# A change to a kernel

A Trainium2 kernel in raw Bass for eight cores. Each change is traced through the code before it is run; then its result is given, and at the end why.

## The inputs

From the reference program:

~~~python
kernel_name = 'mk_decoder_postln_d2_seqx_r8_97d042'
~~~

The reference program's inputs, by name, type and shape, before any split over the cores:

~~~text
x: float32 [32, 100, 256]
ctx_512: float32 [32, 1444, 64]
L0_attn_Wq: float32 [256, 256]
L0_attn_bq: float32 [256]
L0_attn_Wk: float32 [256, 256]
L0_attn_bk: float32 [256]
L0_attn_Wv: float32 [256, 256]
L0_attn_bv: float32 [256]
L0_attn_Wo: float32 [256, 256]
L0_attn_bo: float32 [256]
L0_xattn_Wq: float32 [256, 256]
L0_xattn_Wkv_expand: float32 [512, 64]
L0_xattn_Wout: float32 [256, 256]
L0_ffn_W1: float32 [1024, 256]
L0_ffn_W2: float32 [256, 1024]
L1_attn_w_norm: float32 [256]
L1_attn_w_qkv: float32 [384, 256]
L1_attn_w_out: float32 [256, 256]
L1_xattn_Wq: float32 [2048, 256]
L1_xattn_w_kc_q: float32 [16, 128, 192]
L1_xattn_w_kc_kv: float32 [16, 128, 64]
L1_xattn_W_qr: float32 [16, 192, 64]
L1_xattn_W_kr: float32 [16, 64, 64]
L1_xattn_Wo: float32 [256, 2048]
L1_ffn_w_gate: float32 [1024, 256]
L1_ffn_w_up: float32 [1024, 256]
L1_ffn_w_down: float32 [256, 1024]
~~~

## The kernel

This version passes the check below. Parts that the changes do not touch are left out, as marked.

~~~python
from contextlib import ExitStack
import numpy as np
import concourse.bass as bass
from concourse import mybir
F32 = mybir.dt.float32
F16 = mybir.dt.float16
BF16 = mybir.dt.bfloat16
ALU = mybir.AluOpType
ACT = mybir.ActivationFunctionType
AX = mybir.AxisListType
P = 128
CORES = 8
BY_BATCH = ("x", "ctx_512")
SLOTS = 4
HALF = SLOTS // 2
D = 256
DC = D // P
FF = 1024
FC = FF // P
LAT = 64
H0, HD0 = 16, 16
H1, KV1, HD1 = 32, 8, 8
HX, KX, QX, RX = 16, 128, 192, 64
QH = QX // 2
NKEY = 1444
NCH = 12
KP = -(-NKEY // NCH)
LASTK = NKEY - (KP - 1) * NCH
EPS = 1e-5
MAGIC = 12582912.0
QMAX, QMIN = 32767.0, -32768.0
ACT_SCALE = 0.1
PART1 = 4 * HD1
NEG = -1.0e30
HPB = 4
VROWS = P // HPB
SUM_ROW = HD0
NPIECE = 3
UH = 4
UNITS = HX // UH
PAIRS = NCH // 2
CPIECE = NCH // NPIECE
FRONT = (["xT0", "qk0", "v0", "kv_x0", "out_a0", "ln1", "xT1", "q_x0"]
# ... lines 44 to 48 left out
LAG = 1
LONG_LAG = 3
GROW = "hid_a"
SHRINK = "quant_xT"
STARTS = [t for t, stage in enumerate(FRONT) if not isinstance(stage, tuple) or stage[2] == "turn" or stage[1:] == (0, "scores")]
GROUPS = [FRONT[lo:hi] for lo, hi in zip(STARTS, STARTS[1:] + [len(FRONT)])]
def group_of(stage):
    return next(g for g, group in enumerate(GROUPS) if stage in group)
def lag_of(g):
    grown = max(0, g - group_of(GROW) + 1)
    shrunk = max(0, g - group_of(SHRINK) + 1)
    return max(LAG, min(LONG_LAG, LAG + grown) - shrunk)
def front_order():
    taken = 0
    for g in range(len(GROUPS)):
        for stage in GROUPS[g]:
            for j in range(HALF):
                yield stage, j
        while taken < g + 1 - lag_of(g):
            for stage in GROUPS[taken]:
                for j in range(HALF, SLOTS):
                    yield stage, j
            taken += 1
LATE = [stage for group in GROUPS[len(GROUPS) - LAG:] for stage in group]
def chunk_keys(c):
    return KP if c < LASTK else KP - 1
def chunk_at(c):
    return c * KP if c < LASTK else LASTK * KP + (c - LASTK) * (KP - 1)
def shape_constants(T):
    ident = np.eye(P, dtype=np.float32)
    causal = np.where(np.tril(np.ones((T, T), bool)), 0.0, NEG).astype(np.float32)
    def heads_of_rows(width):
        return (np.arange(P)[:, None] // width == np.arange(P // width)[None, :]).astype(np.float32)
    def picked(hd):
        picks = np.zeros((P, HPB, hd + 1), np.float32)
        for h in range(HPB):
            for d in range(hd):
                picks[h * VROWS + d, h, d] = 1.0
            picks[h * VROWS + SUM_ROW, h, hd] = 1.0
        return picks
# ... lines 89 to 91 left out
    cos1 = np.tile(np.concatenate([c, c], 1), (1, H1 + KV1)).astype(np.float32)
    sin1 = np.tile(np.concatenate([-s, s], 1), (1, H1 + KV1)).astype(np.float32)
# ... lines 94 to 101 left out
def decoder_kernel(nc, a):
    B, T, _ = a["x"].shape
    assert B == SLOTS and T <= P and HPB * T <= 512
    UQ = UH * T
    HU = UQ // 2
    with ExitStack() as ctx:
        def sb(name, shape, dt=F32):
            return ctx.enter_context(nc.sbuf_tensor(name, shape, dt))
        sems = {}
        def sem(name):
            if name not in sems:
                sems[name] = ctx.enter_context(nc.semaphore(name))
            return sems[name]
        ident = sb("ident_sb", [P, P])
        ident_b = sb("ident_b", [P, P], BF16)
        ident_h = sb("ident_h", [P, P], F16)
        ident_m = sb("ident_m", [P, P], F16)
        ones = sb("ones", [P, P])
        mhalf = sb("mhalf", [P, 1])
        eps = sb("eps", [P, 1])
        per_d = sb("per_d", [P, 1])
        causal = sb("causal_sb", [T, T])
        mask = sb("mask", [T, HPB, T], BF16)
        rows0 = sb("rows0_sb", [P, P // HD0])
        rows1 = sb("rows1_sb", [P, P // PART1])
        picks0 = sb("picks0_sb", [P, HPB, HD0 + 1])
        picks1 = sb("picks1_sb", [P, HPB, HD1 + 1])
        cos1 = sb("cos1_sb", [T, (H1 + KV1) * HD1])
        sin1 = sb("sin1_sb", [T, (H1 + KV1) * HD1])
        cosx = sb("cosx_sb", [KP, NCH * LAT])
        sinx = sb("sinx_sb", [KP, NCH * LAT])
        w_a0_all = sb("a0_weights", [P, 4, DC, D])
        w_a0 = {k: w_a0_all[:, n] for n, k in enumerate(("Wq", "Wk", "Wv", "Wo"))}
        b_a0 = sb("a0_biases", [P, 3, DC])
# ... lines 136 to 142 left out
        NQKV = (H1 + 2 * KV1) * HD1
# ... lines 144 to 149 left out
        def per_slot(name, shape, dt=F32):
            return [sb(f"{name}{j}", shape, dt) for j in range(SLOTS)]
# ... lines 152 to 189 left out
        xstat = per_slot("xstat", [T, 16])
# ... lines 191 to 194 left out
        keyT_hi = [b.bitcast(F16)[:, 0:NKEY] for b in hid_room]
# ... lines 196 to 209 left out
        keyT_lo = [b[0:LAT + 1].bitcast(F16)[:, 0:NKEY] for b in low_room]
# ... lines 211 to 214 left out
        def part(rows, *shape):
            n = int(np.prod(shape))
            at = used[0]
            used[0] += n
            views = [r[0:rows, at:at + n] for r in room]
            if len(shape) == 2:
                views = [w.rearrange("p (a b) -> p a b", a=shape[0]) for w in views]
            return views
# ... lines 223 to 231 left out
        psum = ctx.enter_context(nc.psum_tensor("psum", [P, 8, 512], F32))
        SCORE = (0, 1)
        ACC = 2
        WORK = (3, 4, 5, 6, 7)
        LATE_BANKS = (5, 6, 7)
        front_bank = [psum[:, b, :] for b in (0, 5, 6, 7)]
        PVC = HPB * T
        def group_keys(j):
            return rot[j][:, H1 * HD1:].rearrange("t (g d) -> t g d", g=KV1).unsqueeze(2)\
                .broadcast_to([T, KV1, H1 // KV1, HD1])
# ... lines 242 to 256 left out
        ROTATE_AT = [FRONT[FRONT.index(first) + n] for first in (("x0", H0 // HPB - 1, "turn"), ("a1", 0, "turn"))
                     for n in range(4)]
        ROTATE_STEPS = range(6, 30, 3)
        ROUND_AT = "hid_b"
        PREP_FROM = "ln3"
        PREP_TO = "out_a1"
        PREP_SLOTS = (1, 3)
        prep_points = [(stage, j) for stage, j in front_order() if j in PREP_SLOTS
                       and FRONT.index(PREP_FROM) <= FRONT.index(stage) < FRONT.index(PREP_TO)]
        PREPARE = {prep_points[n * len(prep_points) // (3 * HX)]: n for n in range(3 * HX)}
        assert len(PREPARE) == 3 * HX
        def half_sem(name, j):
            return sem(f"{name}_{'ab'[j // HALF]}")
        def need(eng, name, j, r=0, R=1):
            eng.wait_ge(sem(name), j * R + r + 1)
        step_count = {"vector_step": 0, "pool_step": 0}
        def after_step(eng, name):
            step_count[name] += 1
            eng.wait_ge(sem(name), step_count[name])
        def need_round(eng, name, j, r, R):
            eng.wait_ge(half_sem(name, j), r * HALF + j % HALF + 1)
        FILL = {"ln3": 1, "normed": 2, "quant_x": 3, "quant_xT": 1, "qkv1": 1, "rope": 2, "low1": 2, "qT1": 1, "kT1": 1,
                "kT1_pause": 3, ("a1", 0, "scores"): 2, ("a1", 1, "scores"): 2, "quant_o": 3, "out_a1": 2}
        FILL_TURN, FILL_QUERY, FILL_MAX, FILL_ROW, FILL_CHUNK = 4, 4, 2, 4, 4
        EARLY_KEYS = {(("a1", 2 * n, "values"), SLOTS - 1): n for n in range(NPIECE)}
        EARLY_BANKS = (4,)
        def early_bank(n):
            return psum[:, EARLY_BANKS[n % len(EARLY_BANKS)], :]
        NORMS = ("ln1", "ln2", "ln3", "ln4")
        XNORMS = ("ln5", "final")
        def need_nth(eng, name, j, tag, tags):
            if tags is XNORMS:
                eng.wait_ge(sem(name), norm_order.index((tag, j, 0)) + 1)
            else:
                eng.wait_ge(half_sem(name, j), tags.index(tag) * HALF + j % HALF + 1)
        def norm_sem(name, j):
            return sem(name) if name.startswith("xnorm") else half_sem(name, j)
        NU = SLOTS * UNITS
        NPAIR = NU * PAIRS
        SUM_OPS = PAIRS
        def added(g):
            U, p = divmod(g, PAIRS)
            return U * SUM_OPS + max(p, 1)
        EARLY_HEADS = HX // 2 // UNITS * (UNITS - 1)
        MAXIMA = UH // 2 * NPIECE
        MAX_AT = (0, 1, 3, 4, MAXIMA, MAXIMA, MAXIMA)
        def maxima_of(U, lo, hi):
            return [("max", U, k) for k in range(lo, hi)]
        KEYS_AT = (2, 4, 5)
        FFN = [("gate", 0), ("up", 0), ("gate", 1), ("up", 1)]
        def between(U, p):
            uses = []
            j, u = divmod(U, UNITS)
            if U + 1 < NU:
                uses += [maxima_of(U + 1, k, k + 1) for k in range(MAX_AT[p], MAX_AT[p + 1])]
            if p == 4 and u == 0 and j > 0:
                uses.append([("out", j - 1, 0)])
            if u == 1 and j > 0 and p == 1:
                uses.append([("flip", j - 1, 0)])
            if u == 1 and 0 < j < SLOTS - 1 and 1 < p <= 1 + len(FFN):
                uses.append([(FFN[p - 2][0], j - 1, FFN[p - 2][1])])
            if u == 2 and 0 < j < SLOTS - 1 and p == 1:
                uses.append([("down", j - 1, 0)])
            if u == UNITS - 2 and p in KEYS_AT and j < SLOTS - 1:
                uses.append([("keys", j + 1, KEYS_AT.index(p))])
            if p == 0 and u == UNITS - 2 and j + 1 < SLOTS:
                uses.append([("turn", j + 1, 0)])
            return uses
        def unit_items(g):
            U, p = divmod(g, PAIRS)
            j, u = divmod(U, UNITS)
            uses = between(U, p)
            chunks = [("chunk", n, 0) for n in (2 * g + 2, 2 * g + 3) if n < NU * NCH]
            late = [("out_begin", j, 0)] if g == NPAIR - 2 else []
            if g in ROTATE_STEPS:
                late.append(("rotate", 0, HALF * 4 + ROTATE_STEPS.index(g)))
            everything = [use for group in uses for use in group]
            pairs = [("pair", g - 1, 0), ("pair", g, 0)] if p % 2 else []
            if p < PAIRS - 1:
                first, second, rest = uses[0] if uses else [], uses[1] if len(uses) > 1 else [], \
                    [use for group in uses[2:] for use in group]
                items = first + chunks + second if p == 0 else chunks[:1] + first + chunks[1:] + second + pairs
                items += [("sums", U - 1, 0)] if p == 3 and U >= 1 else []
                items += rest
                items += [("query", U + 2, 0)] if p == PAIRS - 2 and U + 2 < NU else []
                items += late
            else:
                items = [("row", U + 1, 0)] if U + 1 < NU else []
                items += pairs + chunks[:1] + [("context", U, 0)] + chunks[1:] + everything + late
            if (u, p) == (UNITS - 1, 0) and j < SLOTS - 1:
                items.append(("ones", j + 1, 0))
            if j > 0 and (u, p) in NORM_AT and (j < SLOTS - 1 or u == 0):
                items.append((NORM_AT[u, p], j - 1, 0))
            return items
        NORM_AT = {(0, 4): "ln5", (0, 5): "ln5_end", (2, 1): "final", (2, 3): "final_end"}
        def opening():
            late = [("front", j, stage) for stage in LATE for j in range(HALF, SLOTS)]
            ends = [("front_end", j, 0) for j in range(SLOTS)]
            return ends[:1] + [("turn", 0, 0)] + late + [("query", 0, 0)] + ends[1:] \
                + maxima_of(0, 0, MAXIMA) + [("row", 0, 0), ("query", 1, 0)] \
                + [("chunk", 0, 0), ("chunk", 1, 0)]
        def tail():
            i, j = SLOTS - 2, SLOTS - 1
            return [("sums", NU - 1, 0), ("gate", i, 0), ("up", i, 0), ("out", j, 0), ("ln5", j, 0), ("gate", i, 1),
                    ("up", i, 1), ("ln5_end", j, 0), ("flip", j, 0), ("down", i, 0), ("gate", j, 0), ("final", i, 0),
                    ("up", j, 0), ("final_end", i, 0), ("gate", j, 1), ("up", j, 1), ("down", j, 0), ("final", j, 0),
                    ("final_end", j, 0)]
        ITEMS = opening() + [x for g in range(NPAIR) for x in unit_items(g)] + tail()
        norm_order = [item for item in ITEMS if item[0] in XNORMS]
        USES = ("keys", "query", "max", "row", "sums", "out", "flip", "gate", "up", "down", "turn")
        numbers = {x: n for n, x in enumerate(x for x in ITEMS if x[0] in USES and x[:2] != ("turn", 0))}
        BY_ACT = ("row", "turn", "flip")
        act_count = {x: n + 1 for n, x in enumerate(x for x in numbers if x[0] in BY_ACT)}
        dve_count = {x: n + 1 for n, x in enumerate(x for x in numbers if x[0] not in BY_ACT)}
        def released(eng, item):
            if item in act_count:
                eng.wait_ge(sem("act_read"), act_count[item])
            else:
                eng.wait_ge(sem("dve_read"), dve_count[item])
        switch = ITEMS.index(("front_end", SLOTS - 1, 0))
        before, last_in, bank_of, first_use = {}, {}, {}, {}
        held = None
        FIRST_QUERY = ("query", 0, 0)
        before[FIRST_QUERY], first_use[FIRST_QUERY], bank_of[FIRST_QUERY] = [], [], SCORE[:1]
# ... lines 381 to 394 left out
        def work_bank(item):
            banks = bank_of[item]
            return psum[:, banks[0]:banks[-1] + 1, :] if len(banks) > 1 else psum[:, banks[0], :]
        @block.sync
        def _(sp):
            sp.dma_start(xf_room[:], a["x"].rearrange("b t d -> t b d")).then_inc(sem("x_in"), 16)
            sp.dma_start(ctx_head[:], a["ctx_512"][:, 0:T, :].rearrange("b t d -> t b d")).then_inc(sem("x_in"), 16)
            sp.dma_start(ident[:], a["ident"]).then_inc(sem("x_in"), 16)
            def load(pairs, name):
                for dst, src in pairs:
                    sp.dma_start(dst[:], src).then_inc(sem(name), 16)
            load(a0_loads, "a0_weights")
            load(table_loads, "tables")
            load(a1_loads, "a1_weights")
            load(x0_loads, "x0_weights")
            def load_head(h):
                i = h % 2
                if h >= 2:
                    sp.wait_ge(sem("head_weights_used"), h - 1)
                for dst, src in ((w128_h[i], a["head_w128"][h]), (w96_h[i], a["head_w96"][h]), (w64_h[i], a["head_w64"][h])):
                    sp.dma_start(dst, src).then_inc(sem(f"head_weights{i}"), 16)
            for h in range(2):
                load_head(h)
            load(f0_loads, "f0_weights")
            load(rotary_loads, "rotary")
            sp.wait_ge(sem("tables_set"), 1)
            full = (KP - 1) * NCH
            for j in range(SLOTS):
                sp.dma_start(ctx_tok[j][0:KP - 1, :, :], a["ctx_512"][j, 0:full, :].rearrange("(p c) d -> p c d", c=NCH))\
                    .then_inc(sem("ctx_in"), 16)
                sp.dma_start(ctx_tok[j][KP - 1:KP, 0:LASTK, :], a["ctx_512"][j, full:NKEY, :]
                             .rearrange("(p c) d -> p c d", c=LASTK)).then_inc(sem("ctx_in"), 16)
            for h in range(2, HX):
                load_head(h)
            for j in (HALF - 1, SLOTS - 1):
                need(sp, "out_f0", j)
            for dst, src in late_loads:
                sp.dma_start(dst, src).then_inc(sem("late_weights"), 16)
            for j in range(SLOTS):
                need(sp, "final", j)
                sp.dma_start(a["out"][j], y[j][:]).then_inc(sem("stored"), 16)
            sp.wait_ge(sem("stored"), 16 * B)
        @block.tensor
        def _(pe):
            def mm(out, lhsT, rhs, start=True, stop=True):
                return nc.tensor.matmul(out, lhsT, rhs, start=start, stop=stop)
            pe.wait_ge(sem("constants_set"), 1)
            pe.wait_ge(sem("x_in"), 48)
            filler = ones[:].bitcast(BF16)
            def fill(n):
                for _ in range(2 * n):
                    mm(psum[:, ACC, 0:2 * P], ident_b[:], filler)
# ... lines 447 to 468 left out
            def flip(out, src, dtype=F32):
                for c in range(DC):
                    last = nc.tensor.transpose(out[:, c * T:(c + 1) * T], src[:, c * P:(c + 1) * P],
                                               (ident if dtype == F32 else ident_b)[0:T, 0:T])
                return last
            def project(out, lhsT, rhs, chunks):
                for c in range(chunks):
                    last = mm(out, lhsT[:, c, :], rhs[:, c, :], c == 0, c == chunks - 1)
                return last
            def feature_major(out, w, src, cols):
                for n, m in enumerate(cols):
                    for c in range(DC):
                        last = mm(out[:, n * T:(n + 1) * T], w[:, c, m * P:(m + 1) * P], src[:, c, :],
                                  c == 0, c == DC - 1)
                return last
            def attention_round(j, stage):
                tag, r, half = stage
                heads, groups, hd, picks = (H0, H0, HD0, picks0) if tag == "x0" else (H1, KV1, HD1, picks1)
                R = heads // HPB
# ... lines 488 to 596 left out
            def project_heads(out, j, first, end):
                pe.wait_ge(sem("unit_out"), j * UNITS + end * UNITS // (HX // 2))
                for h in range(first, end):
                    last = mm(out[0:T, 0:D], ctxn[h // UH][:, h % UH * T:(h % UH + 1) * T], out_w[:, h, :],
                              h == 0, h == HX // 2 - 1)
                return last
            def turn_keys(out, j, k):
                for c in range(k * CPIECE, (k + 1) * CPIECE):
                    K, at = chunk_keys(c), chunk_at(c) - chunk_at(k * CPIECE)
                    last = nc.tensor.transpose(out[0:LAT, at:at + K], key[j][0:K, c, :], ident[0:K, 0:K])
                return last
            def early_keys(k):
                need(pe, "keys_rotated", 0)
                if k >= len(EARLY_BANKS):
                    pe.wait_ge(sem("early_low"), k - len(EARLY_BANKS) + 1)
                turn_keys(early_bank(k), 0, k).then_inc(sem("early_keys"), 1)
            def take(item):
                for last in before[item]:
                    released(pe, last)
                if any(b in LATE_BANKS for b in first_use[item]):
                    need(pe, "ln4", SLOTS - 1)
                return work_bank(item)
            def score_chunk(n):
                U, c = divmod(n, NCH)
                j = U // UNITS
                if c == 0:
                    need(pe, "key_ones", j)
                    pe.wait_ge(sem("q_again"), U + 1)
                    released(pe, ("row", U, 0))
                if n >= len(SCORE):
                    pe.wait_ge(sem("chunk_exp"), n - len(SCORE) + 1)
                K, at = chunk_keys(c), chunk_at(c)
                out = psum[0:K, SCORE[n % len(SCORE)], 0:UQ]
                mm(out, keyT_hi[j][:, at:at + K], q_hl[U % 2][:], True, False)
                mm(out, keyT_lo[j][:, at:at + K], q_hm[U % 2][:], False, True).then_inc(sem("chunk_scores"), 1)
            def value_pair(g):
                U, p = divmod(g, PAIRS)
                pe.wait_ge(sem("chunk_exp"), (2 * g + 2))
                if p == 0 and U >= 1:
                    pe.wait_ge(sem("context_copied"), U)
                for s in range(2):
                    c = 2 * p + s
                    K = chunk_keys(c)
                    for half in range(2):
                        last = mm(psum[half * LAT:(half + 1) * LAT, ACC, 0:HU], key[U // UNITS][0:K, c, :],
                                  prob[g % 4][0:K, s, half * HU:(half + 1) * HU], c == 0, c == NCH - 1)
                last.then_inc(sem("pairs_used"), 1)
            def walk(items):
                for item in items:
# ... lines 646 to 673 left out
                    elif what == "query":
                        j, u = divmod(i, UNITS)
                        if u < 2 and j == 0:
                            need(pe, "xT4_sb", j)
                        elif u < 2:
                            released(pe, ("turn", j, 0))
                        for pair in range(UH // 2):
                            h = u * UH + 2 * pair
                            for c in range(DC):
                                last = mm(out[:, pair * T:(pair + 1) * T],
                                          score_w[:, c, h:h + 2, :].rearrange("p h l -> p (h l)"),
                                          xTx[j][:, c, :], c == 0, c == DC - 1)
                        last.then_inc(sem("work_ready"), 1)
                        if i == 0:
                            fill(FILL_QUERY)
                    elif what == "max":
                        j = i // UNITS
                        if k == 0:
                            released(pe, ("query", i, 0))
                        heads, piece = k // NPIECE, k % NPIECE
                        lo, hi = chunk_at(piece * CPIECE), chunk_at((piece + 1) * CPIECE)
                        for s in range(2):
                            h = 2 * heads + s
                            last = mm(out[0:T, s, 0:hi - lo], q_hl[i % 2][:, h * T:(h + 1) * T], keyT_hi[j][:, lo:hi])
                        last.then_inc(sem("work_ready"), 1)
                        if i == 0:
                            fill(FILL_MAX)
                    elif what == "row":
                        pe.wait_ge(sem("umax"), (i + 1))
                        for h in range(UH):
                            last = mm(out[LAT:LAT + 1, h * T:(h + 1) * T], umax[:, h:h + 1], ident_m[0:T, 0:T])
                        last.then_inc(sem("work_ready"), 1)
                    elif what == "sums":
# ... lines 707 to 713 left out
                        for n, part_of in enumerate(parts):
                            K = KP if n < 2 else chunk_keys(NCH - 1)
# ... lines 716 to 736 left out
            for stage, j in front_order():
                if (stage, j) == (ROUND_AT, 0):
                    pe.wait_ge(sem("wabs"), 1)
                    mm(psum[:, 3, 0:2], ones[:], wstat[:, 0:2]).then_inc(sem("wabs_sum"), 1)
                front(j, stage)
                fill(FILL.get(stage, 0))
# ... lines 743 to 749 left out
        def _(act):
            def run(out, in_, func=ACT.Copy, **kw):
                return nc.scalar.activation(out, in_, func, **kw)
            def measure_weights():
                act.wait_ge(sem("a1_weights"), 16 * len(a1_loads))
                run(wtmp, w_qkv[:], ACT.Abs, accum_out=wstat[:, 0:1]).then_inc(sem("wabs_qkv"), 1)
                act.wait_ge(sem("wabs_qkv"), 1)
                run(wtmp[:, :, 0:D], w_out[:], ACT.Abs, accum_out=wstat[:, 1:2]).then_inc(sem("wabs"), 1)
            def prepare_head(n):
# ... lines 759 to 761 left out
                if third == 0:
                    act.wait_ge(sem("qrkr"), h + 1)
                    run(qrkr[i].rearrange("p c d -> p (c d)"), psum[0:QH, 1, 0:2 * LAT]).then_inc(sem("qrkr_sb"), 1)
                elif third == 1:
                    act.wait_ge(sem("cqk"), h + 1)
                    run(cqk[i], psum[:, 1, 2 * LAT:3 * LAT]).then_inc(sem("cqk_sb"), 1)
                else:
                    if h == 0:
                        act.wait_ge(sem("wround"), 6)
                    act.wait_ge(sem("head_weights_used"), h + 1)
                    run(out_w[at:at + LAT, h // UH * 2 + h % UH // 2, :], psum[at:at + LAT, 3, 0:D])
                    run(score_w[:, :, h, :], psum[:, 3, D:D + DC * LAT].rearrange("p (c d) -> p c d", c=DC))\
                        .then_inc(sem("head_stored"), 1)
            def two(src):
                return src[:, 0:DC * T].rearrange("p (c t) -> p c t", c=DC)
            def front(j, stage):
                bank = front_bank[j]
                if isinstance(stage, tuple):
# ... lines 780 to 784 left out
                    elif half != "scores":
                        need_round(act, tag + "_turned", j, r, R + 1)
                        if half == "turn":
                            run(probsT[j][:], bank[0:T, 0:HPB * T].rearrange("p (h t) -> p h t", h=HPB), ACT.Exp,
                                scale=hd ** -0.5).then_inc(half_sem(tag + "_exp", j), 1)
                        if r > 1:
                            need_round(act, tag + "_attn", j, r - 2, R)
# ... lines 792 to 807 left out
                elif stage == "kv_x0":
                    need(act, "kv_x0", j)
                    act.wait_ge(sem("tables_set"), 1)
                    run(kT0[j][:], two(bank)).then_inc(sem("kT0"), 1)
                    run(vaug[j][:, :, 0:HD0], bank[0:T, DC * T:DC * T + D].rearrange("p (h d) -> p h d", h=H0))\
# ... lines 813 to 824 left out
                elif stage in ("quant_xT", "quant_oT"):
                    need(act, stage, j)
                    run(quantT[j][:], two(bank.bitcast(BF16))).then_inc(sem(stage + "_sb"), 1)
                elif stage == "rope":
                    need(act, "rotated", j)
                    q = rot[j][:, 0:H1 * HD1].rearrange("t (h d) -> t h d", d=HD1)
                    for s in (0, 2):
                        run(qparts[j][:, :, s, :], q)
                    for s in (0, 1):
                        last = run(kparts[j][:, :, s, :].rearrange("t (g r) d -> t g r d", g=KV1), group_keys(j))
                    last.then_inc(sem("high1"), 1)
                elif stage == "qT1":
                    need(act, "qT1", j)
                    run(qpartsT[j][:], bank.bitcast(F16)[:, 0:H1 // HPB * T].rearrange("p (r t) -> p r t", t=T))\
                        .then_inc(sem("qT1_sb"), 1)
            def copy_keys(j, k, w):
                lo, hi = chunk_at(k * CPIECE), chunk_at((k + 1) * CPIECE)
                run(keyT_hi[j][0:LAT, lo:hi], w[0:LAT, 0:hi - lo])
                run(keyT_hi[j][LAT:P, lo:hi], w[0:LAT, 0:hi - lo]).then_inc(sem("key_again"), 1)
            def early_keys(k):
                need(act, "a1_v", 0)
                act.wait_ge(sem("early_keys"), k + 1)
                copy_keys(0, k, early_bank(k))
            def exp_chunk(n):
                g, s = divmod(n, 2)
                act.wait_ge(sem("chunk_scores"), (n + 1))
                if g >= 4:
                    act.wait_ge(sem("pairs_used"), (g - 3))
                    act.wait_ge(sem("prob_sum"), added(g - 4))
                K = chunk_keys(n % NCH)
                run(prob[g % 4][0:K, s, :], psum[0:K, SCORE[n % len(SCORE)], 0:UQ], ACT.Exp).then_inc(sem("chunk_exp"), 1)
            def walk(items):
                for item in items:
                    what, i, k = item
                    if what == "front":
                        front(i, k)
                    elif what == "chunk":
                        exp_chunk(i)
                    elif what == "context":
                        act.wait_ge(sem("pairs_used"), (i + 1) * PAIRS)
                        u = i % UNITS
                        run(ctxn[u // 2][:, u % 2 * HU:(u % 2 + 1) * HU], psum[:, ACC, 0:HU]).then_inc(sem("context_copied"), 1)
                    elif item == ("turn", 0, 0):
                        act.wait_ge(sem("xT4"), 1)
                        run(xTx[0][:], two(front_bank[0])).then_inc(sem("xT4_sb"), 1)
                    elif what in ("turn", "keys", "query", "flip", "gate", "row"):
                        act.wait_ge(sem("work_ready"), numbers[item] + 1)
                        w = work_bank(item)
                        if what == "turn":
                            run(xTx[i][:], two(w)).then_inc(sem("act_read"), 1)
                        elif what == "row":
                            run(q_hm[i % 2][LAT:LAT + 1, :], w[LAT:LAT + 1, 0:UQ]).then_inc(sem("act_read"), 1)
                        elif what == "keys":
                            copy_keys(i, k, w)
                        elif what == "query":
# ... lines 880 to 885 left out
                        else:
                            run(fhid[:, k, :], w[:, 0:HPB * T], ACT.Tanh, scale=0.5).then_inc(sem("tanh"), 1)
            for stage, j in front_order():
                if (stage, j) == (ROUND_AT, 0):
# ... lines 890 to 897 left out
        def _(dve):
            V = nc.vector
# ... lines 900 to 905 left out
            def round_weights():
# ... lines 907 to 911 left out
                V.reciprocal(wstat[:, 4:6], wstat[:, 2:4]).then_inc(sem("wscale"), 1)
                V.tensor_scalar(wstat[:, 6:8], wstat[:, 2:4], 1.0 / 127.0, None, ALU.mult).then_inc(sem("wscale"), 1)
                dve.wait_ge(sem("wscale"), 3)
                dve.wait_ge(sem("wabs"), 1)
                for n, (w, wi, width) in enumerate(((w_qkv, w_qkv_i, NQKV), (w_out, w_out_i, D))):
                    t = wtmp[:, :, 0:width]
                    V.tensor_scalar(t, w[:], wstat[:, 4 + n:5 + n], MAGIC, ALU.mult, ALU.add).then_inc(sem("wround"), 1)
                    dve.wait_ge(sem("wround"), 3 * n + 1)
                    V.tensor_scalar(t, t, MAGIC, -1.0, ALU.subtract, ALU.max).then_inc(sem("wround"), 1)
                    dve.wait_ge(sem("wround"), 3 * n + 2)
                    V.tensor_scalar(wi[:], t, 1.0, None, ALU.min).then_inc(sem("wround"), 1)
                    dve.wait_ge(sem("wround"), 3 * n + 3)
            def variance(j, tag, tags, name, t, st):
                V.bn_stats(st[:, 0:6], t[:]).then_inc(sem("vector_step"), 1)
                after_step(dve, "vector_step")
                V.bn_aggr(st[:, 6:8], st[:, 0:6]).then_inc(norm_sem(name + "_var", j), 1)
            def normalise(j, tag, tags, name, out, t, st):
                need_nth(dve, name + "_rstd", j, tag, tags)
                V.tensor_scalar(out[:], t[:], st[:, 6:7], st[:, 9:10], ALU.subtract, ALU.mult).then_inc(sem(tag), 1)
            def residual(j, ready, tag):
                need(dve, ready, j)
                V.tensor_tensor(xf[j][:], front_bank[j][0:T, 0:D], xf[j][:], ALU.add).then_inc(sem("vector_step"), 1)
                after_step(dve, "vector_step")
                variance(j, tag, NORMS, "norm", xf[j], stat[j])
            def attention_round(j, stage):
                tag, r, half = stage
                heads, hd = (H0, HD0) if tag == "x0" else (H1, HD1)
                R = heads // HPB
# ... lines 940 to 957 left out
            def quantise(pair, src, col, tag):
# ... lines 959 to 967 left out
                after_step(dve, "vector_step")
                V.tensor_scalar(both[:, :, 5:6], both[:, :, 4:5], 127.0, None, ALU.mult).then_inc(sem("vector_step"), 1)
                after_step(dve, "vector_step")
                for j in pair:
# ... lines 972 to 976 left out
            def front(j, stage):
# ... lines 978 to 984 left out
                elif stage == "v0":
                    need(dve, "v0", j)
                    need(dve, "phi", j)
                    for c in range(DC):
                        V.scalar_tensor_tensor(out=kv0[j][:, c, :], in0=bank[:, c * T:(c + 1) * T],
                                               scalar=b_a0[:, 2, c:c + 1], in1=reluq[j][:, 1, c, :],
                                               op0=ALU.add, op1=ALU.mult).then_inc(sem("phi_v"), 1)
                    need(dve, "phi_v", j, 1, 2)
                    for c in range(DC):
# ... lines 994 to 1034 left out
                elif stage == "rope":
                    need(dve, "rot_sin", j)
                    n = (H1 + KV1) * HD1
                    V.tensor_tensor(qkv[j][:, 0:n], qkv[j][:, 0:n], cos1[:], ALU.mult).then_inc(sem("vector_step"), 1)
                    after_step(dve, "vector_step")
                    V.tensor_tensor(rot[j][:], rot[j][:], qkv[j][:, 0:n], ALU.add).then_inc(sem("rotated"), 1)
# ... lines 1041 to 1055 left out
                elif stage == "out_a1":
                    need(dve, "out_a1", j)
                    V.scalar_tensor_tensor(out=xf[j][:], in0=bank[0:T, 0:D], scalar=stat[j][:, 11:12],
                                           in1=xf[j][:], op0=ALU.mult, op1=ALU.add).then_inc(sem("vector_step"), 1)
                    after_step(dve, "vector_step")
                    variance(j, "ln4", NORMS, "norm", xf[j], stat[j])
            def ones_row(j):
                V.memset(keyT_lo[j][LAT:LAT + 1, :], 1.0).then_inc(sem("key_ones"), 1)
            def lower_keys(j, k, w):
                dve.wait_ge(sem("key_again"), j * NPIECE + k + 1)
                lo, hi = chunk_at(k * CPIECE), chunk_at((k + 1) * CPIECE)
                return V.tensor_tensor(keyT_lo[j][0:LAT, lo:hi], w[0:LAT, 0:hi - lo], keyT_hi[j][0:LAT, lo:hi],
                                       ALU.subtract)
            def walk(items):
                for item in items:
                    what, i, k = item
                    if item in dve_count:
                        w = work_bank(item)
                        if what != "gate":
                            dve.wait_ge(sem("work_ready"), numbers[item] + 1)
                    if what == "front":
                        front(i, k)
                    elif what == "ones":
                        ones_row(i)
                    elif what == "front_end":
                        normalise(i, "ln4", NORMS, "norm", x[i], xf[i], stat[i])
                    elif what == "gate":
                        need(dve, "tanh", i, k, 2)
                        V.scalar_tensor_tensor(out=fhid[:, k, :], in0=fhid[:, k, :], scalar=1.0, in1=w[:, 0:HPB * T],
                                               op0=ALU.add, op1=ALU.mult).then_inc(sem("dve_read"), 1)
                    elif what == "up":
                        released(dve, ("gate", i, k))
                        V.scalar_tensor_tensor(out=fhid[:, k, :], in0=w[:, 0:HPB * T], scalar=0.5, in1=fhid[:, k, :],
                                               op0=ALU.mult, op1=ALU.mult)\
                            .then_inc(sem("dve_read"), 1)
                    elif what == "down":
# ... lines 1092 to 1111 left out
                    elif what == "sums":
                        if i >= 1:
                            dve.wait_ge(sem("unit_out"), i)
                        V.reciprocal(drec[:], w[:, 0:HU]).then_inc(sem("dve_read"), 1)
                        released(dve, item)
                        dve.wait_ge(sem("context_copied"), (i + 1))
                        u = i % UNITS
                        c = ctxn[u // 2][:, u % 2 * HU:(u % 2 + 1) * HU]
                        V.tensor_tensor(c, c, drec[:], ALU.mult).then_inc(sem("unit_out"), 1)
                    elif what == "out":
                        V.tensor_tensor(x[i][:], w[0:T, 0:D], x[i][:], ALU.add).then_inc(sem("dve_read"), 1)
                        released(dve, item)
                    elif what == "ln5":
                        variance(i, "ln5", XNORMS, "xnorm", x[i], xstat[i])
                    elif what == "ln5_end":
                        normalise(i, "ln5", XNORMS, "xnorm", y[i], x[i], xstat[i])
                    elif what == "final":
                        variance(i, "final", XNORMS, "xnorm", y[i], xstat[i])
                    elif what == "final_end":
                        normalise(i, "final", XNORMS, "xnorm", y[i], y[i], xstat[i])
            for stage, j in front_order():
                front(j, stage)
                if (stage, j) == (ROUND_AT, 0):
                    round_weights()
                if (stage, j) in EARLY_KEYS:
                    k = EARLY_KEYS[stage, j]
                    lower_keys(0, k, early_bank(k)).then_inc(sem("early_low"), 1)
                if (stage, j) == ("hid_a", SLOTS - 1):
                    ones_row(0)
            walk(ITEMS)
        @block.gpsimd
        def _(pool):
            G = nc.gpsimd
            G.memset(ones[:], 1.0)
            G.memset(mhalf[:], -0.5)
            G.memset(eps[:], EPS)
            G.memset(per_d[:], 1.0 / D).then_inc(sem("constants_set"), 1)
            for j in range(SLOTS):
                G.memset(vaug[j][:], 1.0)
                G.memset(qparts[j][:], 0.0)
                G.memset(kparts[j][:], 0.0)
            G.memset(ctx_room[:], 0.0).then_inc(sem("tables_set"), 1)
            pool.wait_ge(sem("tables"), 16 * len(table_loads))
            def root(j, tag, tags, name, st):
                need_nth(pool, name + "_var", j, tag, tags)
                G.tensor_tensor(st[:, 8:9], st[:, 7:8], eps[0:T, :], ALU.add).then_inc(sem("pool_step"), 1)
                after_step(pool, "pool_step")
                G.tensor_tensor(st[:, 9:10], st[:, 8:9], mhalf[0:T, :], ALU.pow).then_inc(norm_sem(name + "_rstd", j), 1)
            def block_keys(j, tag, r):
                heads, rows, blocks, keysT = (H0, rows0, kblock, kT0) if tag == "x0" else (H1, rows1, kblock1, kpartsT)
                per = rows.shape[1] // HPB
                if r >= 2:
                    need_round(pool, tag + "_scores", j, r - 2, heads // HPB)
                at = r % per * HPB
                G.tensor_tensor(blocks[j][:, r % 2, :, :],
                                keysT[j][:, r // per:r // per + 1, :].broadcast_to([P, HPB, T]),
                                rows[:, at:at + HPB].unsqueeze(2).broadcast_to([P, HPB, T]), ALU.mult)\
                    .then_inc(half_sem(tag + "_kblock", j), 1)
            def front(j, stage):
                if isinstance(stage, tuple):
                    tag, r, half = stage
                    if half == "scores" and r + 1 < (H0 if tag == "x0" else H1) // HPB:
                        block_keys(j, tag, r + 1)
                elif stage == "kv_x0":
                    need(pool, "kT0", j)
                    block_keys(j, "x0", 0)
                elif stage in ("out_a0", "out_x0", "out_f0", "out_a1"):
                    tag = {"out_a0": "ln1", "out_x0": "ln2", "out_f0": "ln3", "out_a1": "ln4"}[stage]
                    root(j, tag, NORMS, "norm", stat[j])
                elif stage == "normed":
                    need(pool, "squares", j)
                    G.tensor_tensor(stat[j][:, 12:13], stat[j][:, 10:11], per_d[0:T, :], ALU.mult)\
                        .then_inc(sem("pool_step"), 1)
                    after_step(pool, "pool_step")
                    G.tensor_tensor(stat[j][:, 14:15], stat[j][:, 12:13], eps[0:T, :], ALU.add)\
                        .then_inc(sem("pool_step"), 1)
                    after_step(pool, "pool_step")
                    G.tensor_tensor(stat[j][:, 13:14], stat[j][:, 14:15], mhalf[0:T, :], ALU.pow)\
                        .then_inc(sem("rms"), 1)
                elif stage == "qkv1":
                    need(pool, "qkv1_sb", j)
                    n = (H1 + KV1) * HD1
                    q3 = qkv[j][:, 0:n].rearrange("t (h d) -> t h d", d=HD1)
                    r3 = rot[j][:].rearrange("t (h d) -> t h d", d=HD1)
                    s3 = sin1[:].rearrange("t (h d) -> t h d", d=HD1)
                    half = HD1 // 2
                    G.tensor_tensor(r3[:, :, 0:half], q3[:, :, half:HD1], s3[:, :, 0:half], ALU.mult)
                    G.tensor_tensor(r3[:, :, half:HD1], q3[:, :, 0:half], s3[:, :, half:HD1], ALU.mult)\
                        .then_inc(sem("rot_sin"), 1)
                    G.tensor_copy(vaug[j][:, 0:KV1, 0:HD1], qkv[j][:, n:].rearrange("t (g d) -> t g d", g=KV1))\
                        .then_inc(sem("a1_v"), 1)
                elif stage == "kT1":
                    need(pool, "kT1_sb", j)
                    block_keys(j, "a1", 0)
            def rotate_keys(j, n):
                half = LAT // 2
                sx = sinx[:].rearrange("p (c d) -> p c d", c=NCH)
                if n == 0:
                    pool.wait_ge(sem("ctx_in"), 32 * SLOTS)
                    pool.wait_ge(sem("rotary"), 16 * len(rotary_loads))
                    if j > 0:
                        need(pool, "keys_rotated", j - 1)
# ... lines 1214 to 1217 left out
                elif n == 2:
                    need(pool, "keyrot", j)
                    G.tensor_tensor(ctx_tok[j][:], ctx_tok[j][:], cosx[:].rearrange("p (c d) -> p c d", c=NCH),
                                    ALU.mult).then_inc(sem("key_cos"), 1)
                else:
                    need(pool, "key_cos", j)
                    G.tensor_tensor(key[j][:], ctx_tok[j][:], keyrot[:], ALU.add).then_inc(sem("keys_rotated"), 1)
            def add_probabilities(g):
                U, p = divmod(g, PAIRS)
                if p == 0 or g == NPAIR - 1:
                    return
                pool.wait_ge(sem("chunk_exp"), (2 * g + 2))
                if g > 1:
                    pool.wait_ge(sem("prob_sum"), (U * SUM_OPS + p - 1))
                K = chunk_keys(2 * p)
                old = prob[(g - 1) % 4] if p == 1 else psums
                G.tensor_tensor(psums[0:K, :, :], old[0:K, :, :], prob[g % 4][0:K, :, :], ALU.add)\
                    .then_inc(sem("prob_sum"), 1)
                if p == PAIRS - 1:
                    pool.wait_ge(sem("prob_sum"), (U * SUM_OPS + p))
                    if U >= 1:
                        pool.wait_ge(sem("work_ready"), numbers[("sums", U - 1, 0)] + 1)
                    G.tensor_tensor(ptotal[0:KP, :], psums[0:KP, 0, :], psums[0:KP, 1, :], ALU.add)\
                        .then_inc(sem("prob_sum"), 1)
            def walk(items):
                for item in items:
                    what, i, k = item
                    if what == "front":
                        front(i, k)
                    elif what == "rotate":
                        rotate_keys(*pieces[k])
                    elif what == "pair":
                        add_probabilities(i)
                    elif what in ("ln5", "final"):
                        root(i, what, XNORMS, "xnorm", xstat[i])
# ... lines 1253 to 1258 left out
def kernel(**inputs):
# ... lines 1260 to 1262 left out
    T = v["x"].shape[1]
# ... lines 1264 to 1281 left out
    for name, arr in v.items():
# ... lines 1283 to 1286 left out
        args[name] = nc.dram_tensor(f"in_{name}", shape, mybir.dt.from_np(arr.dtype), kind="ExternalInput").ap()
    per_core = v["x"].shape[0] // CORES
    args["out"] = nc.dram_tensor("out_x", (per_core,) + v["x"].shape[1:], F32, kind="ExternalOutput").ap()
# ... lines 1290 to 1295 left out
~~~

## The check

Each version is built for the chip and then run in the instruction-level simulator with its race detector on. The run must end, and the outputs must be finite and agree with the reference within bounds. A version can fail by a data race, a semaphore race, a deadlock, NaN or inf, wrong values, a read of memory that it has not written, or a refusal by the build. The simulator fills memory that was never written with NaN and refuses most reads of bytes that still belong to an earlier tile.

## Change 1, to the kernel above

~~~diff
--- before.py
+++ after.py
@@ -120,6 +120,7 @@
         mhalf = sb("mhalf", [P, 1])
         eps = sb("eps", [P, 1])
         per_d = sb("per_d", [P, 1])
+        minus = sb("minus", [P, 1])
         causal = sb("causal_sb", [T, T])
         mask = sb("mask", [T, HPB, T], BF16)
         rows0 = sb("rows0_sb", [P, P // HD0])
@@ -302,15 +303,13 @@
         MAX_AT = (0, 1, 3, 4, MAXIMA, MAXIMA, MAXIMA)
         def maxima_of(U, lo, hi):
             return [("max", U, k) for k in range(lo, hi)]
-        KEYS_AT = (2, 4, 5)
+        KEYS_AT = (0, 2, 4)
         FFN = [("gate", 0), ("up", 0), ("gate", 1), ("up", 1)]
         def between(U, p):
             uses = []
             j, u = divmod(U, UNITS)
             if U + 1 < NU:
                 uses += [maxima_of(U + 1, k, k + 1) for k in range(MAX_AT[p], MAX_AT[p + 1])]
-            if p == 4 and u == 0 and j > 0:
-                uses.append([("out", j - 1, 0)])
             if u == 1 and j > 0 and p == 1:
                 uses.append([("flip", j - 1, 0)])
             if u == 1 and 0 < j < SLOTS - 1 and 1 < p <= 1 + len(FFN):
@@ -342,13 +341,12 @@
                 items += late
             else:
                 items = [("row", U + 1, 0)] if U + 1 < NU else []
+                items += [("out", j - 1, 0)] if u == 0 and j > 0 else []
                 items += pairs + chunks[:1] + [("context", U, 0)] + chunks[1:] + everything + late
-            if (u, p) == (UNITS - 1, 0) and j < SLOTS - 1:
-                items.append(("ones", j + 1, 0))
-            if j > 0 and (u, p) in NORM_AT and (j < SLOTS - 1 or u == 0):
+            if j > 0 and (u, p) in NORM_AT and (j < SLOTS - 1 or NORM_AT[u, p].startswith("ln5")):
                 items.append((NORM_AT[u, p], j - 1, 0))
             return items
-        NORM_AT = {(0, 4): "ln5", (0, 5): "ln5_end", (2, 1): "final", (2, 3): "final_end"}
+        NORM_AT = {(0, 5): "ln5", (1, 0): "ln5_end", (2, 2): "final", (2, 4): "final_end"}
         def opening():
             late = [("front", j, stage) for stage in LATE for j in range(HALF, SLOTS)]
             ends = [("front_end", j, 0) for j in range(SLOTS)]
@@ -430,7 +428,19 @@
                 need(sp, "out_f0", j)
             for dst, src in late_loads:
                 sp.dma_start(dst, src).then_inc(sem("late_weights"), 16)
+            def repeat_keys(j):
+                for k in range(NPIECE):
+                    sp.wait_ge(sem("key_again"), j * NPIECE + k + 1)
+                    lo, hi = chunk_at(k * CPIECE), chunk_at((k + 1) * CPIECE)
+                    sp.dma_start(keyT_hi[j][LAT:P, lo:hi], keyT_hi[j][0:LAT, lo:hi]).then_inc(sem("key_twice"), 16)
+            sp.wait_ge(sem("key_ones"), 1)
+            for j in range(1, SLOTS):
+                need_round(sp, "a1_scores", j, H1 // HPB - 1, H1 // HPB)
+                sp.dma_start(keyT_lo[j][LAT:LAT + 1, :], keyT_lo[0][LAT:LAT + 1, :]).then_inc(sem("ones_again"), 16)
+            repeat_keys(1)
             for j in range(SLOTS):
+                if j + 2 < SLOTS:
+                    repeat_keys(j + 2)
                 need(sp, "final", j)
                 sp.dma_start(a["out"][j], y[j][:]).then_inc(sem("stored"), 16)
             sp.wait_ge(sem("stored"), 16 * B)
@@ -620,7 +630,10 @@
                 U, c = divmod(n, NCH)
                 j = U // UNITS
                 if c == 0:
-                    need(pe, "key_ones", j)
+                    if j == 0:
+                        need(pe, "key_ones", j)
+                    else:
+                        pe.wait_ge(sem("ones_again"), 16 * (SLOTS - 1))
                     pe.wait_ge(sem("q_again"), U + 1)
                     released(pe, ("row", U, 0))
                 if n >= len(SCORE):
@@ -690,6 +703,8 @@
                         j = i // UNITS
                         if k == 0:
                             released(pe, ("query", i, 0))
+                            if i % UNITS == 0 and j > 0:
+                                pe.wait_ge(sem("key_twice"), 16 * NPIECE * j)
                         heads, piece = k // NPIECE, k % NPIECE
                         lo, hi = chunk_at(piece * CPIECE), chunk_at((piece + 1) * CPIECE)
                         for s in range(2):
@@ -839,6 +854,9 @@
                         .then_inc(sem("qT1_sb"), 1)
             def copy_keys(j, k, w):
                 lo, hi = chunk_at(k * CPIECE), chunk_at((k + 1) * CPIECE)
+                if j > 0:
+                    run(keyT_hi[j][0:LAT, lo:hi], w[0:LAT, 0:hi - lo]).then_inc(sem("key_again"), 1)
+                    return
                 run(keyT_hi[j][0:LAT, lo:hi], w[0:LAT, 0:hi - lo])
                 run(keyT_hi[j][LAT:P, lo:hi], w[0:LAT, 0:hi - lo]).then_inc(sem("key_again"), 1)
             def early_keys(k):
@@ -864,6 +882,10 @@
                         act.wait_ge(sem("pairs_used"), (i + 1) * PAIRS)
                         u = i % UNITS
                         run(ctxn[u // 2][:, u % 2 * HU:(u % 2 + 1) * HU], psum[:, ACC, 0:HU]).then_inc(sem("context_copied"), 1)
+                    elif what in ("ln5_end", "final_end"):
+                        tag, t = ("ln5", x[i]) if what == "ln5_end" else ("final", y[i])
+                        need_nth(act, "xnorm_rstd", i, tag, XNORMS)
+                        run(y[i][:], t[:], ACT.Identity, scale=xstat[i][:, 9:10], bias=xstat[i][:, 11:12]).then_inc(sem(tag), 1)
                     elif item == ("turn", 0, 0):
                         act.wait_ge(sem("xT4"), 1)
                         run(xTx[0][:], two(front_bank[0])).then_inc(sem("xT4_sb"), 1)
@@ -1075,8 +1097,6 @@
                             dve.wait_ge(sem("work_ready"), numbers[item] + 1)
                     if what == "front":
                         front(i, k)
-                    elif what == "ones":
-                        ones_row(i)
                     elif what == "front_end":
                         normalise(i, "ln4", NORMS, "norm", x[i], xf[i], stat[i])
                     elif what == "gate":
@@ -1123,12 +1143,8 @@
                         released(dve, item)
                     elif what == "ln5":
                         variance(i, "ln5", XNORMS, "xnorm", x[i], xstat[i])
-                    elif what == "ln5_end":
-                        normalise(i, "ln5", XNORMS, "xnorm", y[i], x[i], xstat[i])
                     elif what == "final":
                         variance(i, "final", XNORMS, "xnorm", y[i], xstat[i])
-                    elif what == "final_end":
-                        normalise(i, "final", XNORMS, "xnorm", y[i], y[i], xstat[i])
             for stage, j in front_order():
                 front(j, stage)
                 if (stage, j) == (ROUND_AT, 0):
@@ -1145,6 +1161,7 @@
             G.memset(ones[:], 1.0)
             G.memset(mhalf[:], -0.5)
             G.memset(eps[:], EPS)
+            G.memset(minus[:], -1.0)
             G.memset(per_d[:], 1.0 / D).then_inc(sem("constants_set"), 1)
             for j in range(SLOTS):
                 G.memset(vaug[j][:], 1.0)
@@ -1156,7 +1173,14 @@
                 need_nth(pool, name + "_var", j, tag, tags)
                 G.tensor_tensor(st[:, 8:9], st[:, 7:8], eps[0:T, :], ALU.add).then_inc(sem("pool_step"), 1)
                 after_step(pool, "pool_step")
-                G.tensor_tensor(st[:, 9:10], st[:, 8:9], mhalf[0:T, :], ALU.pow).then_inc(norm_sem(name + "_rstd", j), 1)
+                if tags is NORMS:
+                    G.tensor_tensor(st[:, 9:10], st[:, 8:9], mhalf[0:T, :], ALU.pow).then_inc(norm_sem(name + "_rstd", j), 1)
+                    return
+                G.tensor_tensor(st[:, 9:10], st[:, 8:9], mhalf[0:T, :], ALU.pow).then_inc(sem("pool_step"), 1)
+                after_step(pool, "pool_step")
+                G.tensor_tensor(st[:, 10:11], st[:, 6:7], st[:, 9:10], ALU.mult).then_inc(sem("pool_step"), 1)
+                after_step(pool, "pool_step")
+                G.tensor_tensor(st[:, 11:12], st[:, 10:11], minus[0:T, :], ALU.mult).then_inc(norm_sem(name + "_rstd", j), 1)
             def block_keys(j, tag, r):
                 heads, rows, blocks, keysT = (H0, rows0, kblock, kT0) if tag == "x0" else (H1, rows1, kblock1, kpartsT)
                 per = rows.shape[1] // HPB
~~~

### Trace

1. Hunks in order.
 - `minus` is a new [P,1] F32 buffer.
 - `KEYS_AT` becomes (0,2,4). `out` for slot j-1 moves from p=4 to p=5. The `ones` items go, and `NORM_AT` is shifted.
 - SP gains `repeat_keys` (DMA of keyT_hi rows 0:64 to 64:128, semaphore `key_twice`) and three row DMAs into keyT_lo[1..3] (semaphore `ones_again`).
 - PE's first chunk of a slot waits on `ones_again` for j>0, and its first max of a slot waits on `key_twice`.
 - ACT `copy_keys` writes one half for j>0. ACT takes `ln5_end` and `final_end` from DVE.
 - DVE loses `ones`, `ln5_end` and `final_end`.
 - Pool sets `minus`, and `root` for XNORMS writes xstat columns 9, 10 and 11.

2. `minus` and `root`. `G.memset(minus[:], -1.0)` precedes the `per_d` memset that raises `constants_set`. PE waits on that before any matmul, and `root` waits on `_var`, which descends from PE work, so the read is late. Column 9 is followed by `after_step`, column 10 likewise, and column 11 raises `xnorm_rstd`. Every `pool_step` increment is met by one count, and the early `return` for NORMS keeps the old pair. xstat is [T,16], so columns 9 to 11 exist. Column 6 comes from `bn_aggr`, whose completion raises the awaited semaphore. All operands are SBUF. The algebra is x*rstd + (-mean*rstd), which equals the old subtract and multiply.

3. ACT normalisation. `run(y[i][:], t[:], ACT.Identity, scale=xstat[i][:, 9:10], bias=xstat[i][:, 11:12])` uses two [T,1] pointers, and the Trainium skill (ScalarE: Activation LUTs) says an ACTIVATE takes scale and bias as per-partition pointers, with cheap functions such as identity in every table set. The wait is `xnorm_rstd` at the index in `norm_order`, rebuilt from the new ITEMS. Are columns 6 to 11 overwritten for `final` while ACT still reads for `ln5`? DVE's `final` follows `down` in ITEMS. For slot 0, ln5_end is at U=5 p=0, flip at U=5 p=1, FFN at p=2..5, down at U=6 p=1, final at U=6 p=2. The FFN products need flip's output, and flip consumes y. The printed walk omits flip's PE wait, but `sem("ln5")` is still raised, now by ACT, once per slot in the same order. The old code also needed a cross-engine wait from y's writer to PE, under that name. In `final_end` y is read and written in place after DVE's variance, through Pool. SP's `need(sp, "final", j)` counts ACT's increments in slot order 0..3.

4. Norms at the end. For j=3, the condition keeps ln5 at U=12 p=5 and ln5_end at U=13 p=0, ahead of flip at U=13 p=1. `final` for slot 2 remains in `tail()`. No norm is doubled or lost.

5. Moving `out`. PE's `project_heads` waits on `unit_out`. For slot 0 the fourth increment is from `("sums", 3)` at U=4 p=3, before out at U=4 p=5. Can ACT overwrite ctxn[0] with unit 4's context before out reads it? Items at p=5 run row, out, pairs, chunk, context. ACT waits `pairs_used` >= 30, raised by the last pair's matmul, issued after out's matmuls. The Trainium skill states that MATMULs start and complete in program order, so out's reads are over. DVE `out` precedes `ln5`, appended last in that group.

6. Keys schedule. At u=2, p=0 the groups are one max, keys 0, turn: `first`, `second` and `rest` in that order. At p=2 they are a max and keys 1; at p=4 keys 2 alone. Query U+2 at p=4 still follows the turn. Rotation: steps g=6..27 carry pieces 8..15, so both later slots are rotated before g=36 (slot 2) and g=60 (slot 3). The body of `rotate_keys` is partly left out, but its positions are printed.

7. `key_twice`. ACT increments `key_again` three times for slot 0 and three per later slot. SP for slot 1 waits 4, 5, 6 and issues three DMAs of 16. PE's first max of U=4, at U=3 p=0, waits 48. All three DMAs are required. Could slot 2's DMAs fill that count? They wait `key_again` 7, from keys at U=6, which PE turns after passing the 48 wait at U=3. The same holds for 96 and 144. Rows 0:64 are written before `key_again`, so DMA reads are ordered, and DVE's `lower_keys` only reads them. PE's wait covers both halves.

8. Does SP block in a cycle? Order is repeat 1, repeat 2, final 0, repeat 3, final 1. Final 0 is at U=6 p=4, beside the last keys of slot 2. Repeat 3 needs U=10, and PE first needs it at U=11 p=0. Final 1 falls at U=10 p=4 and is awaited after repeat 3. Each wait looks back in ITEMS, so no cycle. The other new SP waits are `key_ones` 1, from the front, and `a1_scores` at 7*2+2=16, 15, 16 on the half semaphores, whose maximum is 8*2=16.

9. Lost wait: `key_ones` j+1 came after `lower_keys` on DVE, so it also ordered the PE read of keyT_lo. Is that order still present? Chunk 48 (U=4, c=0) is issued at U=3 p=5. Between it and keys 2 of slot 1 (U=2 p=4) stand six maxima, rows and queries over five WORK banks. PE's `row` for U=4 waits `umax`, produced by DVE maxima placed after `lower_keys`, and the maxima retake banks through `dve_read` counts that pass the keys' own. The chunk then waits `released(("row", 4, 0))`. The order survives.

10. Ones rows. The source is keyT_lo[0] row 64, memset by DVE with `key_ones`, awaited by SP. Destinations are single partitions of 1444 F16; lower_keys touches rows 0:64 only. PE waits 48, all three DMAs. The open question is which front buffers `low_room[1..3]` alias, since writing moved from u=3 p=0 to just after the last a1 scores round. Lines 196 to 209 are left out. For slot 0, `ones_row(0)` already runs at (hid_a, slot 3), and lower_keys(0) runs while slot 0 is at most three groups ahead, so slot 0's room is dead before its a1 ends. The wait at a1's last scores is later in its slot's life than that, but the rooms of slots 1 to 3 may be different ones.

11. Hazard on keyT_hi rows 64:128 over `hid_room`: DMA follows `key_again`, after ACT, after PE's turn, which PE issues after every front stage. Closed by `work_ready`. Space: `minus` holds four bytes a partition; the total cannot be formed.

12. Weighing. No printed line yields a failure. The riskiest new access is the early DMA into keyT_lo[1..3] row 64; `need_round(sp, "a1_scores", j, H1 // HPB - 1, H1 // HPB)` is the line meant to order it, and an unseen alias read or write that this wait does not order could break it, as a data race. The bank assignment for the reordered items is computed from ITEMS, partly unseen. The forecast is a pass.

Verdict before the run: it passes the check (chance of passing: 75 in 100).

### Result

The version passed the check.

## Why change 1 passed

A near version failed with a data race:

~~~text
RaceCondition: Single-core race (core 0)
WRITE(expq0) without proper synchronization with prior op READ(expq0) which is PE instruction #1634, but this WRITE is only synchronized with PE instructions through #1631.
Prior Instruction I-2505 :  PE Matmult wait:S[unit_out]>=4 out=[dt.float32@psum_set+1536:[[4096, 100], [1, 256]]] in=[dt.float32@out_w_set:[[2048, 128], [1, 256]], dt.float32@expq0_set:[[400, 128], [1, 100]]] start_tensor_calc=True stop_tensor_calc=False tile_size=(128, 128) tile_position=(0, 0) 
[cut]
~~~

From that version to this one:

~~~diff
--- before.py
+++ after.py
@@ -311,6 +311,4 @@
             if U + 1 < NU:
                 uses += [maxima_of(U + 1, k, k + 1) for k in range(MAX_AT[p], MAX_AT[p + 1])]
-            if p == 5 and u == 0 and j > 0:
-                uses.append([("out", j - 1, 0)])
             if u == 1 and j > 0 and p == 1:
                 uses.append([("flip", j - 1, 0)])
@@ -344,4 +342,5 @@
             else:
                 items = [("row", U + 1, 0)] if U + 1 < NU else []
+                items += [("out", j - 1, 0)] if u == 0 and j > 0 else []
                 items += pairs + chunks[:1] + [("context", U, 0)] + chunks[1:] + everything + late
             if j > 0 and (u, p) in NORM_AT and (j < SLOTS - 1 or NORM_AT[u, p].startswith("ln5")):
~~~

The place that broke in the near version is the moved projection of slot j-1. It reads `ctxn`, the `expq0` of the message, whose matmul reads it together with `out_w` as `project_heads` does, while ACT's "context" for the new slot's unit 0 rewrites `ctxn[0]` columns 0:HU.

The write's own wait is `act.wait_ge(sem("pairs_used"), (i + 1) * PAIRS)`, 30 for unit 4. That increment sits on the last `value_pair` matmul, so it covers only PE instructions issued before it. Just before it, in `exp_chunk`, ACT also waits for the first of the two score chunks, which stands right after the pairs, so its order reaches no further than that chunk. The rule comes from the code and the message: the projection must precede, in PE's queue, the last matmul that ACT has waited for.

In the passing version `items += [("out", j - 1, 0)] if u == 0 and j > 0 else []` stands before `pairs`, so program order on PE puts all its reads under count 30.

The near version placed "out" at p == 5 through `between`, hence in `everything`, after `pairs` and "context". The projection then followed every matmul that ACT had waited for, with the two matmuls of the second score chunk between, which fits #1631 and #1634. The message shows it: the reader is Matmult #1634 with `wait:S[unit_out]>=4`, the projection's first matmul by its start flag, while the write is ordered only through PE #1631. In the kernel before the change "out" stood at p == 4, a whole pair step earlier.

The trace in hindsight. The forecast was right. Step 5 decided it: it listed "row, out, pairs, chunk, context" and tied ACT's wait for 30 to a matmul issued after the projection, the order whose reversal raced in the near version. Recounted: U=4 gives (4+1)*6 = 30; `key_twice` 16*3*j gives 48, 96, 144; the a1 waits are 16, 15, 16. Steps 6 and 10 rested partly on left-out lines (`rotate_keys`, the aliases of `low_room`), and step 3 on the unseen PE wait for flip. The pass settles for this check the doubt over the early row-64 DMAs and that flip wait; nothing is thereby shown for a chip.

To carry over. When an item moves in a per-engine work list, check that its reads are still issued before the matmul whose semaphore count lets another engine overwrite the buffer it reads.
